# Two mixture-of-experts passes around linear attention with a quantised feed-forward

A Trainium2 kernel in raw Bass, and a series of changes to it. Each change is traced through the code, then its result is given.

The kernel routes 2048 tokens, as 16 tiles of 128 rows in four groups, to eight experts through 23 expert tiles. Pool gathers the rows, PE transposes and multiplies them, ACT applies the ReLU, DVE evacuates PSUM and SP stores the results, which Pool gathers back so that DVE can add them into `x`. The four batches then pass through linear attention and a feed-forward with clipped levels, and `experts(1)` runs a second expert pass on the rows in `pay`. Each engine has its own instruction stream, and hand-placed semaphores such as `xT_ready`, `h_ps`, `hT_ready` and `y_ps` order the engines' uses of the SBUF buffers and of the eight PSUM banks. Several stages overlap: the attention rows of batch 0 are normalised while the last expert tiles still run.

## The inputs

The reference program's inputs, by name, type and shape:

~~~text
L0_attn_x: float32 [4, 512, 128]
L0_attn_ln1_g: float32 [128]
L0_attn_ln1_b: float32 [128]
L0_attn_wq: float32 [128, 128]
L0_attn_wk: float32 [128, 128]
L0_attn_wv: float32 [128, 128]
L0_attn_wo: float32 [128, 128]
L0_attn_ln2_g: float32 [128]
L0_attn_ln2_b: float32 [128]
L0_attn_w1: float32 [128, 512]
L0_attn_w2: float32 [512, 128]
L0_ffn_router_W: float32 [128, 8]
L0_ffn_router_b: float32 [8]
L0_ffn_W1: float32 [8, 128, 512]
L0_ffn_b1: float32 [8, 512]
L0_ffn_W2: float32 [8, 512, 128]
L0_ffn_b2: float32 [8, 128]
~~~

## The kernel

This version passes the check below. Parts that the changes do not touch are left out, as marked.

~~~python
import numpy as np
import concourse.bass as bass
from concourse import mybir
from contextlib import ExitStack
P = 128
D = 128
B = 4
S = 512
TOK = B * S
T = TOK // P
GT = S // P
NG = T // GT
NE = 8
F = 512
FC = F // P
H = 16
DH = D // H
LEVELS = 256
HALF = LEVELS // 2
NT = (TOK + NE * (P - 1)) // P
NV = NG * NE
TPE = TOK // P
TPE_BITS = TPE.bit_length() - 1
UPTO = [(S * (g + 1) + NE * (P - 1)) // P for g in range(NG)]
BACK = {17: (0, 1), 18: (2, 3), 20: (4, 5), 21: (6, 7)}
PICKED = 2 * GT
PARTS = 2
NV1 = PARTS * NE
SURE = (TOK - S - NE * (P - 1) + P - 1) // P
CODES = NE * TPE + 1
ALIGNED = 32
MEAN_AT, RSTD_AT, TOK_AT, LG_AT = D, D + 1, D + 2, D + 4
PW = LG_AT + NE
FILL = CODES * P * PW // P
UNROLL = 8
RING = 4
FIRST = 3
LEAD = 4
AHEAD = UNROLL + 2
UNPACED, STEP, PACED_BACK = 5, 1.53, 2
DEEP = 4
FILL_AT, FILL_PARTS = 10, 4
ROWS_BY_ACT = 4
ROWS_BY_POOL = 3
POOL_ROWS = 2
W2_BY_ACT = 3
H1_BY_POOL = 2
WARM_START, WARM_FRONT, WARM_ROUTE, WARM_GATHER, WARM_STEP, WARM_TAIL = 14, 6, 16, 14, 6, 10
EPS = 1e-5
MAGIC = 1.5 * 2.0 ** 23
W1_AT, B1_AT, B2_AT, W2_AT, EW = 0, F, F + FC, F + FC + D, F + FC + D + FC * D
CW = W2_AT
def bc(ap, shape):
    return ap.broadcast_to(list(shape))
def macaron_kernel(nc, x_d, g1_d, b1_d, wq_d, wk_d, wv_d, wo_d, g2_d, b2_d, w1_d, w2_d,
# ... lines 56 to 58 left out
    ALU, ACT, AX = mybir.AluOpType, mybir.ActivationFunctionType, mybir.AxisListType.X
    x_v = x_d.rearrange("b (p j) d -> p b j d", j=GT)
    xn_scr = nc.dram_tensor("xn_scratch", [TOK, D], f32, kind="Internal").ap()
    xn_scr_v = xn_scr.rearrange("(b p j) d -> p b j d", b=NG, j=GT)
    slot_scr = nc.dram_tensor("slot_scratch", [NT * P, D], f32, kind="Internal").ap()
    slot_scr_v = slot_scr.rearrange("(k p) d -> p k d", p=P)
    row_scr = nc.dram_tensor("row_scratch", [CODES * P, PW], f32, kind="Internal").ap()
# ... lines 66 to 69 left out
    with ctx:
        def sb(name, shape, dt=f32):
            return ctx.enter_context(nc.sbuf_tensor(name, shape, dt))
        def sem(name):
            return ctx.enter_context(nc.semaphore(name))
# ... lines 75 to 177 left out
        bank = [ctx.enter_context(nc.psum_tensor(f"bank{i}", [P, 512], f32)) for i in range(8)]
        x_in = [sem(f"x_in{g}") for g in range(NG)]
        rw_in = sem("rw_in")
        rb_in = sem("rb_in")
        whole_ready = sem("whole_ready")
        eb_in = sem("eb_in")
        w_in = sem("w_in")
        ew_in = sem("ew_in")
        const_ready = sem("const_ready")
        pool_chain = sem("pool_chain")
        dve_chain = sem("dve_chain")
        ebias_ready = sem("ebias_ready")
        rwmean_ps = sem("rwmean_ps")
        rwc_ready = sem("rwc_ready")
# ... lines 192 to 228 left out
        last_ps = sem("last_ps")
        hT_ready = sem("hT_ready")
        y_ps = sem("y_ps")
        y_ready = sem("y_ready")
        y_stored = [sem(f"y_stored{g}") for g in range(NG)]
        w2_in = sem("w2_in")
        yb_in = [sem(f"yb_in{g}") for g in range(NG)]
        a_var = sem("a_var")
        a_log = sem("a_log")
        a_guess = sem("a_guess")
        a_ready = sem("a_ready")
        h1_ready = sem("h1_ready")
        h1_by_pool = sem("h1_by_pool")
# ... lines 242 to 288 left out
        PICKS = [[(0, 2), (2, 2)], [(g, 1) for g in range(NG)]]
        def picks(m, g=NG - 1):
            return m * len(PICKS[0]) + 1 + [first + n > g for first, n in PICKS[m]].index(True)
        LN = [(kind, b) for kind in ("m0", "l", "m1") for b in range(B)]
        LN_AT = {k: i + 1 for i, k in enumerate(LN)}
        def uses(ahead):
            return len(range(ahead, NT, UNROLL))
# ... lines 296 to 312 left out
        def tiles_of(g):
            return UPTO[g] - (UPTO[g - 1] if g else 0)
        def load_w2(eng, experts):
            for e in experts:
                eng.dma_start(ew[:, e, W2_AT:EW].rearrange("p (c d) -> p c d", d=D),
                              ew2_d[e, :, :].rearrange("(c p) d -> p c d", p=P)).then_inc(w2_in, 16)
        def up_bank(k, c):
            return bank[6] if k + 1 == NT and c >= FC // 2 else bank[(2, 3, 7)[k % 3]]
        def ups_before_down(m, k):
            first = k + 2 if m == 0 and k > DEEP else k + 1
            return range(first, min(NT, k + (3 if m == 0 and k >= DEEP else 2)))
        def xn_bank(m, g):
            return 0 if m else g % 2
        def hidden_bank(c):
            return bank[(2, 3, 4, 1)[c]]
        def row_bank(b, j):
            return bank[(7, 6, 1, 3)[j]] if b + 1 == B else bank[6 + b % 2]
        def logits_bank(m, g):
            return 5 if m or g < 2 else 6
        block = ctx.enter_context(nc.Block(no_gpsimd_drain=True))
        @block.sync
        def _(sp):
            for g in range(NG):
# ... lines 336 to 347 left out
            def store_slots(k):
                sp.dma_start(slot_scr_v[:, k, :], ysb[:, k, :]).then_inc(y_stored[group_of(k)], 16)
# ... lines 350 to 361 left out
                    store_slots(k - UNROLL)
                load_weights(t, expert_of(codes[k]))
            for n, k in enumerate(range(NT - UNROLL, NT)):
                sp.wait_ge(y_ready, 1 + k)
                store_slots(k)
                for out, src in attention_weights[2 * n:2 * n + 2]:
                    sp.dma_start(out, src).then_inc(w_in, 16)
            sp.wait_ge(fill_ready, FILL_PARTS)
            sp.wait_ge(yb_in[NG - 1], 16 * GT)
            for at in range(0, FILL, T * D):
                n = min(T * D, FILL - at)
                sp.dma_start(row_fill_v[:, at:at + n], xn[:, :, :].rearrange("p t d -> p (t d)")[:, 0:n]).then_inc(fill_done, 16)
            sp.wait_ge(list_ready, 1)
# ... lines 375 to 396 left out
        def _(pool):
            chain = [0]
            def link(ins):
                chain[0] += 1
                ins.then_inc(pool_chain, 1)
                pool.wait_ge(pool_chain, chain[0])
            g = nc.gpsimd
            g.memset(ident[:, :], 0.0).then_inc(pool_chain, 1)
# ... lines 405 to 419 left out
            g.memset(mhalf[:, :, :], -0.5).then_inc(const_ready, 1)
            pool.wait_ge(pool_chain, chain[0])
            g.affine_select(out=ident[:, :], in_=ident[:, :], compare_op=ALU.not_equal, fill=1.0, base=0,
                            pattern=[[-1, P]], channel_multiplier=1).then_inc(const_ready, 1)
# ... lines 424 to 445 left out
            def first_rstd(n):
                ts = slice(n * GT, (n + 1) * GT)
                pool.wait_ge(stats_ready, n + 1)
                link(g.tensor_scalar(vin[:, n % 2, :, 0:1], mv[:, ts, 1:2], 1.0, EPS, ALU.mult, ALU.add))
                g.tensor_tensor(out=rstd[:, ts, 0:1], in0=vin[:, n % 2, :, 0:1], in1=mhalf[:, :, 0:1], op=ALU.pow
                                ).then_inc(rstd_ready, 1)
            def normaliser(at):
                kind, n = LN[at]
                pool.wait_ge(stats_ready, at + 1)
                a, ts = at % 2, slice(n * GT, (n + 1) * GT)
                v = pay[:, ts, RSTD_AT:RSTD_AT + 1] if kind == "m1" else mv[:, ts, 1:2]
                g.tensor_scalar(vin[:, a, :, 0:1], v, 1.0, EPS, ALU.mult, ALU.add).then_inc(pool_chain, 1)
                chain[0] += 1
                if kind == "m1":
                    pool.wait_ge(pool_chain, chain[0])
                    g.tensor_tensor(out=v, in0=vin[:, a, :, 0:1], in1=mhalf[:, :, 0:1], op=ALU.pow).then_inc(rstd_ready, 1)
                    return
                if kind == "l":
                    g.tensor_scalar(nmean[:, a, :, :], mv[:, ts, 0:1], -1.0, None, ALU.mult).then_inc(pool_chain, 1)
                    chain[0] += 1
                    pool.wait_ge(pool_chain, chain[0])
                    link(g.tensor_tensor(out=rstd[:, ts, 0:1], in0=vin[:, a, :, 0:1], in1=mhalf[:, :, 0:1], op=ALU.pow))
                    g.tensor_tensor(out=shift[:, ts, 0:1], in0=rstd[:, ts, 0:1], in1=nmean[:, a, :, :],
                                    op=ALU.mult).then_inc(rstd_ready, 1)
                    return
                pool.wait_ge(pool_chain, chain[0])
                g.tensor_tensor(out=rstd[:, ts, 0:1], in0=vin[:, a, :, 0:1], in1=mhalf[:, :, 0:1], op=ALU.pow
                                ).then_inc(rstd_ready, 1)
            end_selectors()
            pool.wait_ge(const_ready, 2)
            for n in range(NG):
                first_rstd(n)
# ... lines 478 to 493 left out
            last.then_inc(xn_by_pool, 1)
            pool.wait_ge(rf_ready, 1)
            for t in range(T - ROWS_BY_ACT - ROWS_BY_POOL, T - ROWS_BY_ACT):
                g.tensor_scalar(inr[:, t, :], rowid[:, :], rf[:, t:t + 1], token1[:, t:t + 1], ALU.is_equal, ALU.mult
                                ).then_inc(inr_by_pool, 1)
            for m_, pat in ((bmask[:, :, :], [[-DH, H], [0, DH]]), (hmask[:, :], [[-DH, H]])):
                link(g.affine_select(out=m_, in_=m_, compare_op=ALU.is_ge, fill=0.0, base=0,
                                     pattern=pat, channel_multiplier=1))
                g.affine_select(out=m_, in_=m_, compare_op=ALU.is_ge, fill=0.0, base=DH - 1,
                                pattern=[[-s_, n_] for s_, n_ in pat], channel_multiplier=-1).then_inc(const_ready, 1)
            g.memset(pay[:, :, TOK_AT + 1:LG_AT], 0.0).then_inc(pay_ready, 1)
            g.iota(pay[:, :, TOK_AT:TOK_AT + 1].bitcast(i32).squeeze(2).rearrange("p (b j) -> p b j", j=GT),
                   [[S, NG], [1, GT]], base=0, channel_multiplier=GT).then_inc(pay_ready, 1)
            g.memset(vx[:, :, :, D:D + 1], 1.0).then_inc(ones_ready, 1)
            def paced(n):
                half = max(0, int(STEP * n)) - 1
                pool.wait_ge(xg_T, GT + half // 2)
                if half % 2:
                    pool.wait_ge(h_ps, GT - 1 + half // 2)
            def move_rows():
                def gather(k):
# ... lines 515 to 517 left out
                for b in range(NG):
                    pool.wait_ge(xn_stored[b], 16)
                pool.wait_ge(src_ready, 1)
                for k in range(NT):
                    if k >= UNPACED:
                        paced(k - UNPACED)
                    gather(k)
                    if FILL_AT <= k < FILL_AT + FILL_PARTS:
                        ts = slice((k - FILL_AT) * GT, (k - FILL_AT + 1) * GT)
                        g.memset(xn[:, ts, :], 1.0).then_inc(fill_ready, 1)
                pool.wait_ge(posu_ready, 1)
            def bring_back(group, j):
                t = group * GT + j
                if j == 0:
                    pool.wait_ge(y_stored[group], 16 * tiles_of(group))
                if group < PACED_BACK:
                    paced(NT - UNPACED + t)
                elif group + 1 < NG:
                    pool.wait_ge(y_ready, min(NT - 1, UPTO[group] + 1 + j))
                g.indirect_dma_start(out=Yg[:, t, :], out_offset=None, in_=slot_scr[0:UPTO[group] * P, :],
                                     in_offset=bass.IndirectOffsetOnAxis(ap=posu[:, t:t + 1], axis=0)
                                     ).then_inc(yb_in[group], 16)
            def first_rows(b):
                pool.wait_ge(a_ready, b + 1)
                pool.wait_ge(h1T_ps, b - 1)
                for t in range(b * GT, b * GT + H1_BY_POOL):
                    last = g.tensor_scalar(h1[:, b % 2, t % GT, :], x[:, t, :], rstd[:, t, 1:2], shift[:, t, 1:2],
                                           ALU.mult, ALU.add)
                last.then_inc(h1_by_pool, 1)
            def second_rows(b):
                pool.wait_ge(rstd_ready, LN_AT["l", b])
                if b == 0:
                    pool.wait_ge(h1T_ps, 3)
                else:
                    pool.wait_ge(h2T_ps, b - 1)
                for t in range(b * GT, (b + 1) * GT):
                    last = g.tensor_scalar(h1[:, b % 2, t % GT, :], xi[:, t, :], rstd[:, t, 0:1], shift[:, t, 0:1],
                                           ALU.mult, ALU.add)
                last.then_inc(h2_by_pool, 1)
            def residuals(b):
                if b % 2 == 0:
                    pool.wait_ge(h2_by_pool, 1 + b // 2)
                else:
                    pool.wait_ge(h2_ready, 1 + b // 2)
                g.tensor_tensor(out=xi[:, b * GT:(b + 1) * GT, :], in0=xi[:, b * GT:(b + 1) * GT, :],
                                in1=x[:, b * GT:(b + 1) * GT, :], op=ALU.add).then_inc(res_ready, 1)
            def scatter_rows(b, part=range(GT)):
                pool.wait_ge(pos_ready, b + 1)
                for j in part:
                    t = b * GT + j
                    g.indirect_dma_start(out=row_scr, out_offset=bass.IndirectOffsetOnAxis(ap=posu1[:, t:t + 1], axis=0),
                                         in_=pay[:, t, :], in_offset=None).then_inc(scattered[b], 16)
            def store_rows():
                for k in range(NT):
                    t = Tile(k)
                    pool.wait_ge(o_ready, k + 1)
                    g.indirect_dma_start(
                        out=out_rows, in_=ysb[:, k, :], in_offset=None, bounds_check=TOK - 1, oob_is_err=False,
                        out_offset=bass.IndirectOffsetOnAxis(ap=Xp[:, t.ahead, TOK_AT:TOK_AT + 1].bitcast(u32), axis=0)
                        ).then_inc(out_done[t.ahead], 16)
            move_rows()
            for b in range(B):
                for j in range(GT):
                    bring_back(b, j)
            pool.wait_ge(w_in, 16 * 10)
            g.tensor_scalar(gb[:, 2:4], gb[:, 2:4], 10.0, None, ALU.mult).then_inc(gb_ready, 1)
            first_rows(2)
            g.tensor_scalar(ew[:, :, B1_AT:W2_AT], ew[:, :, B1_AT:W2_AT], 0.5, None, ALU.mult).then_inc(b2_halved, 1)
            first_rows(3)
            normaliser(LN_AT["l", 0] - 1)
            second_rows(0)
# ... lines 589 to 596 left out
            residuals(B - 1)
            pool.wait_ge(fill_done, 16 * len(range(0, FILL, T * D)))
            for b in range(1, B):
                ahead_of = GT // 2 if b + 1 < B else 1
# ... lines 601 to 606 left out
        def _(act):
            A = nc.scalar.activation
# ... lines 609 to 619 left out
            def chances(k):
                t = Tile(k)
                act.wait_ge(xp_in[t.ahead], 16 * (1 + t.round))
                A(ex1[:, t.ahead, :], Xp[:, t.ahead, LG_AT:PW], ACT.Exp).then_inc(ex1_ready, 1)
            def experts(m):
                for k in range(NT):
                    t = Tile(k)
                    if k + 1 < NT:
                        act.wait_ge(h_ps, m * (NT - 1) + 1 + t.k)
                    for c in range(FC):
                        if k + 1 == NT and c % 2 == 0:
                            act.wait_ge(last_ps, m * FC // 2 + 1 + c // 2)
                        last = A(hT[:, t.slot, c * P:(c + 1) * P], up_bank(k, c)[:, c * P:(c + 1) * P],
                                 ACT.Relu, scale=0.5 if m else 1.0, bias=ewc[t.ahead][:, B1_AT + c:B1_AT + c + 1])
                    last.then_inc(hT_ready, 1)
                    if m == 1:
                        chances(k)
                    elif k == NT - 3:
                        guess_rstd(0)
                    elif k == NT - 2:
                        normal1(0, range(2))
                    elif k == NT - 1:
                        normal1(0, range(2, GT))
            def normal1(b, part=range(GT)):
                act.wait_ge(a_ready, b + 1)
                for j in part:
                    t = b * GT + j
                    last = A(h1[:, b % 2, j, :], x[:, t, :], ACT.Identity, scale=rstd[:, t, 1:2], bias=shift[:, t, 1:2])
                if part[-1] == GT - 1:
                    last.then_inc(h1_ready, 1)
            def guess_rstd(b):
                ts = slice(b * GT, (b + 1) * GT)
                act.wait_ge(a_var, 2 * (b + 1))
                A(alog[:, ts, :], avar[:, ts, :], ACT.Ln).then_inc(a_log, 1)
                act.wait_ge(a_log, b + 1)
                A(aguess[:, ts, :], alog[:, ts, :], ACT.Exp, scale=-0.5).then_inc(a_guess, 1)
# ... lines 656 to 666 left out
            def row_hits():
                act.wait_ge(const_ready, 12)
                act.wait_ge(rf_ready, 1)
                for n, t in enumerate(range(T - ROWS_BY_ACT, T)):
                    last = A(off_row[:, n, :], rowid[:, :], ACT.Abs, scale=-1.0, bias=rf[:, t:t + 1])
                last.then_inc(off_ready, 1)
                act.wait_ge(off_ready, 1)
                for n, t in enumerate(range(T - ROWS_BY_ACT, T)):
                    A(inr[:, t, :], off_row[:, n, :], ACT.Relu, scale=minus_token1[:, t:t + 1], bias=token1[:, t:t + 1]
                      ).then_inc(inr_by_act, 1)
# ... lines 677 to 685 left out
            store_xn(3)
            store_xn(POOL_ROWS)
            exponentials()
            row_hits()
            load_w2(act, range(NE - W2_BY_ACT, NE))
            experts(0)
            act.wait_ge(w_in, 16 * 10)
            act.wait_ge(ones_ready, 1)
            def norm1(b):
                act.wait_ge(h1T_ps, b + 1)
                A(h1T[:, b % 2, :], bank[0][:, :], ACT.Identity, scale=gb[:, 0:1], bias=gb[:, 1:2]
                  ).then_inc(h1T_ready, 1)
            def attention_input(b):
                act.wait_ge(a_ready, b + 1)
                for t in range(b * GT, (b + 1) * GT):
                    last = A(xi[:, t, :], x[:, t, :], ACT.Identity, scale=rstd[:, t, 0:1], bias=shift[:, t, 0:1])
# ... lines 702 to 716 left out
            def normal2(b):
                act.wait_ge(rstd_ready, LN_AT["l", b])
                for t in range(b * GT, (b + 1) * GT):
                    last = A(h1[:, b % 2, t % GT, :], xi[:, t, :], ACT.Identity, scale=rstd[:, t, 0:1], bias=shift[:, t, 0:1])
                last.then_inc(h2_ready, 1)
            def norm2(b):
# ... lines 723 to 725 left out
                A(h1T[:, b % 2, :], bank[0][:, :], ACT.Identity, scale=gb[:, 2:3], bias=gb[:, 3:4]
                  ).then_inc(h2T_ready, 1)
            def lookup(b, chunks=range(FC)):
                for c in chunks:
                    act.wait_ge(level_ready, b * FC + c + 1)
                    A(actT[:, b % 2, c, :], level[:, c, :], ACT.Gelu_apprx_tanh, scale=0.1).then_inc(act_ready, 1)
            def take_att(b):
# ... lines 733 to 782 left out
        def _(pe):
            mm = nc.tensor.matmul
            def keep_warm(n):
                for _ in range(n):
                    mm(bank[2][:, :], ones_bf[:, :], bc(ones_bf[:, :].unsqueeze(1), [P, 4, P]), start=True, stop=True)
            pe.wait_ge(const_ready, 2)
            keep_warm(5)
            def turn_xn(m, g):
                if m == 0:
                    pe.wait_ge(x_in[g], 16)
                else:
                    pe.wait_ge(x3_ready, g + 1)
                    pe.wait_ge(h2T_ready, B)
                if g >= 2 - m:
                    pe.wait_ge(xnT_ready, m * NG + g - 1 + m)
                for j in range(GT):
                    t = g * GT + j
                    last = nc.tensor.transpose(bank[xn_bank(m, g)][:, j * P:(j + 1) * P],
                                               pay[:, t, 0:D] if m else x[:, t, :], ident[:, :])
                last.then_inc(xnT_ps, 1)
            def turn_last(j):
                pe.wait_ge(x3_ready, NG + j)
                if j == 0:
                    pe.wait_ge(xnT_ready, 2 * NG - 1)
                turned = nc.tensor.transpose(bank[0 if j < 2 else 4][:, j * P:(j + 1) * P],
                                             pay[:, T - GT + j, 0:D], ident[:, :])
                if j % 2 == 1:
                    turned.then_inc(xnT_ps, 1)
# ... lines 811 to 827 left out
            def ranks():
                R = bank[3]
# ... lines 830 to 867 left out
            def ranks1(b):
                ts = slice(b * GT, (b + 1) * GT)
                R = bank[5][:, GT * NE:2 * GT * NE]
# ... lines 871 to 907 left out
            def sources():
                pe.wait_ge(inq_ready, 1)
                for t in range(T):
                    if t < T - ROWS_BY_ACT - ROWS_BY_POOL:
                        pe.wait_ge(inr_ready, t + 1)
                    elif t < T - ROWS_BY_ACT:
                        pe.wait_ge(inr_by_pool, t + 1 - (T - ROWS_BY_ACT - ROWS_BY_POOL))
                    else:
                        pe.wait_ge(inr_by_act, t + 1 - (T - ROWS_BY_ACT))
                    last = mm(bank[4][:, 0:NT], inr[:, t, :], inq[:, t, :], start=t == 0, stop=t == T - 1)
                last.then_inc(src_ps, 1)
            def turn_first():
                pe.wait_ge(h1_ready, 1)
                for j in range(GT):
                    last = nc.tensor.transpose(bank[0][:, j * P:(j + 1) * P], h1[:, 0, j, :], ident[:, :])
                last.then_inc(h1T_ps, 1)
            def experts(m, e):
                def turn(k):
                    t = Tile(k)
                    if m == 0:
                        pe.wait_ge(g_in[t.ahead], 16 * (1 + t.round))
                    else:
                        pe.wait_ge(xg_ready, t.k + 1)
                    nc.tensor.transpose(bank[t.parity][:, 0:P], Xg[:, t.ahead, :], ident[:, :]).then_inc(xg_T, 1)
                def up(k):
                    t = Tile(k)
                    pe.wait_ge(ewc_in[t.ahead], 16 * (m * uses(t.ahead) + 1 + t.round))
                    pe.wait_ge(xT_ready, m * NT + 1 + t.k)
                    for c in range(FC):
                        last = mm(up_bank(k, c)[:, c * P:(c + 1) * P], ewc[t.ahead][:, c * P:(c + 1) * P],
                                  xT[:, t.slot, :], start=True, stop=True)
                        if k + 1 == NT and c % 2 == 1:
                            last.then_inc(last_ps, 1)
                    if k + 1 < NT:
                        last.then_inc(h_ps, 1)
                def down(k):
                    t = Tile(k)
                    pe.wait_ge(hT_ready, m * NT + 1 + t.k)
                    if m == 0 and k == 0:
                        pe.wait_ge(w2_in, 16 * NE)
                    if k + 2 - m >= NT:
                        pe.wait_ge(o_ready if m else y_ready, t.k - 1)
                    for c in range(FC):
                        last = mm(bank[4 + t.parity][:, 0:D], hT[:, t.slot, c * P:(c + 1) * P],
                                  ew[:, bass.ds(e[k], 1), W2_AT + c * D:W2_AT + (c + 1) * D].squeeze(1), start=c == 0, stop=c == FC - 1)
                    last.then_inc(y_ps, 1)
                turn(0)
                keep_warm(2 if m else 1)
                up(0)
                turn(1)
                for k in range(NT):
                    for n in ups_before_down(m, k):
                        if n + 1 < NT:
                            turn(n + 1)
                        up(n)
                    if m == 0 and k + 1 == NT:
                        turn_first()
                    down(k)
# ... lines 966 to 969 left out
            for g in range(NG):
# ... lines 971 to 975 left out
                if g == 1:
                    pe.wait_ge(eb_in, 16)
                    nc.tensor.transpose(bank[7][:, 0:NE * FC], eb1r[:, :], ident[0:NE * FC, 0:NE * FC]).then_inc(eb1_T, 1)
            ranks()
            tile_list()
            keep_warm(5)
            pe.wait_ge(eid_ready, 1)
            e = load_list(pe, eid[0:1, 0:NT], NE - 1)
            sources()
            keep_warm(11)
            experts(0, e)
            pe.wait_ge(w_in, 16 * 10)
            keep_warm(2)
            def turn1(b):
                if b == 1:
                    pe.wait_ge(h1_by_dve, 1)
                else:
                    pe.wait_ge(h1_by_pool, b - 1)
                    pe.wait_ge(h1_ready, b)
                for j in range(GT):
                    last = nc.tensor.transpose(bank[0][:, j * P:(j + 1) * P], h1[:, b % 2, j, :], ident[:, :])
                last.then_inc(h1T_ps, 1)
            def keys_values(b):
                pe.wait_ge(h1T_ready, b + 1)
                if b >= 1:
                    pe.wait_ge(v_out, b)
                for bk, at, done in ((3, 0, k_ps), (4, D, v_ps)):
                    if b == 0 and bk == 4:
                        pe.wait_ge(y_ready, NT)
                    for j in range(GT):
                        last = mm(bank[bk][:, j * D:(j + 1) * D], h1T[:, b % 2, j * P:(j + 1) * P],
                                  wkv[:, at:at + D], start=True, stop=True)
                    last.then_inc(done, 1)
# ... lines 1009 to 1046 left out
                    pe.wait_ge(h2T_ready, b)
                for j in range(GT):
                    last = nc.tensor.transpose(bank[0][:, j * P:(j + 1) * P], h1[:, b % 2, j, :], ident[:, :])
                last.then_inc(h2T_ps, 1)
            def up2(b, chunks=range(FC)):
                pe.wait_ge(h2T_ready, b + 1)
                for c in chunks:
                    n = b * FC + c
                    if b >= 1:
                        pe.wait_ge(level_ready, n - FC + 1)
                    mm(hidden_bank(c)[:, :], w1[:, c * P:(c + 1) * P], h1T[:, b % 2, :], start=True, stop=True
                       ).then_inc(u_ps, 1)
            def down2(b):
                if b >= 2:
                    pe.wait_ge(x3_ready, 3 if b + 1 == B else b - 1)
                pe.wait_ge(act_ready, (b + 1) * FC)
                for j in range(GT):
                    if j == 1 and b >= 1:
                        logits(1, b - 1)
                    if j == GT - 1 and b >= 1:
                        ranks1(b - 1)
                        if b + 1 == B:
                            turn_last(0)
                            turn_last(1)
                    for c in range(FC):
                        last = mm(row_bank(b, j)[:, j * P:(j + 1) * P], actT[:, b % 2, c, j * P:(j + 1) * P],
                                  w2[:, c, :], start=c == 0, stop=c == FC - 1)
                    if j + 1 == GT or b + 1 == B:
                        last.then_inc(w2_ps, 1)
            for b in range(B):
                keys_values(b)
                queries(b)
                if b == 0:
                    turn1(1)
# ... lines 1081 to 1119 left out
        def _(dve):
            chain = [0]
            v = nc.vector
            def link(ins):
                chain[0] += 1
                ins.then_inc(dve_chain, 1)
                dve.wait_ge(dve_chain, chain[0])
            def later(ins):
                chain[0] += 1
                ins.then_inc(dve_chain, 1)
                return chain[0]
            def statistics(kind, n, src, at=mv):
                for j in range(GT):
                    last = v.bn_stats(stat[:, j, :], src[:, n * GT + j, :])
                link(last)
                for j in range(GT):
                    last = v.bn_aggr(at[:, n * GT + j, :], stat[:, j, :])
                last.then_inc(stats_ready, 1)
                dve.wait_ge(stats_ready, LN_AT[kind, n])
            def pick(m, g, n=1):
                ts, nt = slice(g * GT, (g + n) * GT), n * GT
                lg_at = pay[:, ts, LG_AT:PW] if m else lg[:, ts, :]
                scale = pay[:, ts, RSTD_AT:RSTD_AT + 1] if m else rstd[:, ts, 0:1]
                dve.wait_ge(logits_ps, m * NG + g + n)
                dve.wait_ge(rstd_ready, LN_AT[f"m{m}", g + n - 1])
                link(v.tensor_tensor(out=lg_at,
                                     in0=bank[logits_bank(m, g)][:, 0:nt * NE].rearrange("p (t e) -> p t e", e=NE),
                                     in1=bc(scale, [P, nt, NE]), op=ALU.mult))
                link(v.tensor_tensor(out=lg_at, in0=lg_at,
                                     in1=bc(rb[:, :].unsqueeze(1), [P, nt, NE]), op=ALU.add))
                link(v.tensor_reduce(lmax[:, ts], lg_at, AX, ALU.max))
                v.tensor_tensor(out=lg_at, in0=lg_at, in1=bc(lmax[:, ts].unsqueeze(2), [P, nt, NE]),
                                op=ALU.subtract).then_inc(lg_ready, 1)
                dve.wait_ge(lg_ready, picks(m, g))
                if m == 0 and g == 0:
                    dve.wait_ge(const_ready, 3)
                link(v.scalar_tensor_tensor(out=key[:, ts, :], in0=lg_at, scalar=0.0,
                                            in1=bc(prefer[:, :].unsqueeze(1), [P, nt, NE]),
                                            op0=ALU.is_ge, op1=ALU.mult))
                link(v.tensor_reduce(kmax[:, ts], key[:, ts, :], AX, ALU.max))
                v.tensor_tensor(out=oh[:, ts, :], in0=key[:, ts, :], in1=bc(kmax[:, ts].unsqueeze(2), [P, nt, NE]),
                                op=ALU.is_equal).then_inc(oh_ready, 1)
# ... lines 1162 to 1166 left out
            def row_hits(tiles):
                for t in tiles:
                    v.tensor_scalar(inr[:, t, :], rowid[:, :], rf[:, t:t + 1], token1[:, t:t + 1],
                                    ALU.is_equal, ALU.mult).then_inc(inr_ready, 1)
# ... lines 1171 to 1178 left out
            def route():
# ... lines 1180 to 1186 left out
                R = bank[3]
# ... lines 1188 to 1195 left out
                qf_done = later(v.tensor_scalar(qf[:, :], qf[:, :], MAGIC, MAGIC, ALU.add, ALU.subtract))
                dve.wait_ge(dve_chain, qf_done)
                v.scalar_tensor_tensor(out=rf[:, :], in0=qf[:, :], scalar=-float(P), in1=pos[:, :],
                                       op0=ALU.mult, op1=ALU.add).then_inc(rf_ready, 1)
# ... lines 1200 to 1215 left out
            def place(b):
                ts = slice(b * GT, (b + 1) * GT)
                R = bank[5][:, GT * NE:2 * GT * NE].rearrange("p (t e) -> p t e", e=NE)
                dve.wait_ge(rank1_ps, b + 1)
                link(v.tensor_tensor(out=v3[:, ts, :], in0=R, in1=oh[:, ts, :], op=ALU.mult))
                with nc.allow_low_precision(reason="a sum of one whole number below 2 to the 14 and zeros"):
                    v.tensor_reduce(posu1[:, ts], v3[:, ts, :], AX, ALU.add).then_inc(pos_ready, 1)
                if b + 1 < NG:
                    with nc.allow_low_precision(reason="sums of up to 16 ones"):
                        v.tensor_reduce(ohsum[:, :], oh[:, 0:(b + 1) * GT, :].rearrange("p t e -> p e t"), AX, ALU.add
                                        ).then_inc(ohsum_ready, 1)
            def take_hits():
                dve.wait_ge(hits_ps, 2)
                v.tensor_copy(hits[:, :], bank[6][:, NT:NT + 1]).then_inc(hits_ready, 1)
# ... lines 1230 to 1239 left out
            def experts(m):
                def take_x(k):
                    t = Tile(k)
                    dve.wait_ge(xg_T, m * NT + 1 + t.k)
                    v.tensor_copy(xT[:, t.slot, :], bank[t.parity][:, 0:P]).then_inc(xT_ready, 1)
                def take_y(k):
                    t = Tile(k)
                    dve.wait_ge(y_ps, m * NT + 1 + t.k)
                    if m == 0:
                        v.tensor_tensor(out=ysb[:, t.k, :], in0=bank[4 + t.parity][:, 0:D],
                                        in1=ewc[t.ahead][:, B2_AT:W2_AT], op=ALU.add).then_inc(y_ready, 1)
                    else:
                        dve.wait_ge(dve_chain, rest_done[k])
                        v.scalar_tensor_tensor(out=ysb[:, k, :], in0=bank[4 + t.parity][:, 0:D],
                                               scalar=gate1[:, k:k + 1], in1=ysb[:, k, :], op0=ALU.mult, op1=ALU.add
                                               ).then_inc(o_ready, 1)
                def normal(k):
                    t = Tile(k)
                    dve.wait_ge(xp_in[t.ahead], 16 * (1 + t.round))
                    if k >= UNROLL:
                        dve.wait_ge(xg_T, NT + 1 + k - UNROLL)
                    v.tensor_scalar(Xg[:, t.ahead, :], Xp[:, t.ahead, 0:D], Xp[:, t.ahead, MEAN_AT:MEAN_AT + 1],
                                    Xp[:, t.ahead, RSTD_AT:RSTD_AT + 1], ALU.subtract, ALU.mult).then_inc(xg_ready, 1)
                rest_done = {}
                def rest_of_rows(k):
                    t = Tile(k)
                    dve.wait_ge(ex1_ready, k + 1)
                    link(v.tensor_reduce(sum1[:, k:k + 1], ex1[:, t.ahead, :], AX, ALU.add))
                    link(v.reciprocal(gate1[:, k:k + 1], sum1[:, k:k + 1]))
                    rest_done[k] = later(v.scalar_tensor_tensor(
                        out=ysb[:, k, :], in0=ewc[t.ahead][:, B2_AT:W2_AT], scalar=gate1[:, k:k + 1],
                        in1=Xp[:, t.ahead, 0:D], op0=ALU.mult, op1=ALU.add))
                if m == 1:
                    normal(0)
                take_x(0)
                if m == 1:
                    normal(1)
                take_x(1)
                if m == 1:
                    normal(2)
                for k in range(NT):
                    if m == 1 and k + 3 < NT:
                        normal(k + 3)
                    for n in ups_before_down(m, k):
                        if n + 1 < NT:
                            take_x(n + 1)
                    if m == 1:
                        rest_of_rows(k)
                    take_y(k)
                    if m == 0 and k == 19:
                        finish_rstd(0)
                    if m == 0 and k in BACK:
                        take_back(BACK[k])
            def take_back(tiles):
                g = tiles[0] // GT
                if tiles[0] % GT == 0:
                    dve.wait_ge(yb_in[g], 16 * GT)
                for t in tiles:
                    x_done = v.scalar_tensor_tensor(out=x[:, t, :], in0=Yg[:, t, :], scalar=gate[:, t:t + 1],
                                                    in1=x[:, t, :], op0=ALU.mult, op1=ALU.add)
                link(x_done)
                for t in tiles:
                    stat_done = v.bn_stats(stat[:, t % GT, :], x[:, t, :])
                if (tiles[-1] + 1) % GT == 0:
                    link(stat_done)
                    first_variances(g)
# ... lines 1306 to 1317 left out
            def finish_rstd(b):
                ts = slice(b * GT, (b + 1) * GT)
                dve.wait_ge(a_guess, b + 1)
                link(v.scalar_tensor_tensor(out=astep[:, :, :], in0=aguess[:, ts, :], scalar=-0.5, in1=aguess[:, ts, :],
                                            op0=ALU.mult, op1=ALU.mult))
                link(v.tensor_tensor(out=astep[:, :, :], in0=astep[:, :, :], in1=avar[:, ts, :], op=ALU.mult))
                link(v.scalar_tensor_tensor(out=rstd[:, ts, :], in0=astep[:, :, :], scalar=1.5, in1=aguess[:, ts, :],
                                            op0=ALU.add, op1=ALU.mult))
                v.scalar_tensor_tensor(out=shift[:, ts, :], in0=rstd[:, ts, :], scalar=-1.0,
                                       in1=bc(mv[:, ts, 0:1], [P, GT, 2]), op0=ALU.mult, op1=ALU.mult).then_inc(a_ready, 1)
            def combine(g):
                dve.wait_ge(yb_in[g], 16 * GT)
                for t in range(g * GT, (g + 1) * GT):
                    last = v.scalar_tensor_tensor(out=x[:, t, :], in0=Yg[:, t, :], scalar=gate[:, t:t + 1],
                                                  in1=x[:, t, :], op0=ALU.mult, op1=ALU.add)
                link(last)
            def begin0(g):
# ... lines 1335 to 1362 left out
            def second_batch_rows():
                dve.wait_ge(a_ready, 2)
                for t in range(GT, 2 * GT):
                    last = v.tensor_scalar(h1[:, 1, t - GT, :], x[:, t, :], rstd[:, t, 1:2], shift[:, t, 1:2],
                                           ALU.mult, ALU.add)
                last.then_inc(h1_by_dve, 1)
            def phi_k(b):
                s = b % 2
# ... lines 1371 to 1400 left out
            def residual(b):
                dve.wait_ge(wo_ps, b + 1)
                dve.wait_ge(xi_ready, b + 1)
                xb = xi[:, b * GT:(b + 1) * GT, :]
                v.tensor_tensor(out=xb, in0=bank[6][:, :].rearrange("p (t d) -> p t d", d=D), in1=xb, op=ALU.add
                                ).then_inc(x2_ready, 1)
            def begin2(b):
                dve.wait_ge(x2_ready, b + 1)
                statistics("l", b, xi)
            def quantise(b, chunks=range(FC)):
                for c in chunks:
                    n = b * FC + c
                    dve.wait_ge(u_ps, n + 1)
                    if b >= 1:
                        dve.wait_ge(act_ready, n - FC + 1)
                    v.tensor_scalar(level[:, c, :], hidden_bank(c)[:, :], -float(HALF), HALF - 1.0, ALU.max, ALU.min
                                    ).then_inc(level_ready, 1)
            finish_rstd(1)
            second_batch_rows()
# ... lines 1420 to 1445 left out
            begin2(2)
            divide(3)
            quantise(0, range(3))
            residual(3)
            begin2(3)
            quantise(0, range(3, FC))
            for b in range(B - 1):
                quantise(b + 1)
                if b >= 1:
                    pick(1, b - 1)
                    place(b - 1)
                dve.wait_ge(w2_ps, b + 1)
                dve.wait_ge(res_ready, b + 1)
                v.tensor_tensor(out=pay[:, b * GT:(b + 1) * GT, 0:D],
                                in0=bank[6 + b % 2][:, :].rearrange("p (t d) -> p t d", d=D),
                                in1=xi[:, b * GT:(b + 1) * GT, :], op=ALU.add).then_inc(x3_ready, 1)
                dve.wait_ge(x3_ready, b + 1)
                statistics("m1", b, pay[:, :, 0:D], pay[:, :, MEAN_AT:RSTD_AT + 1])
            def last_rows(j):
                t = T - GT + j
                dve.wait_ge(w2_ps, B + j)
                v.tensor_tensor(out=pay[:, t, 0:D], in0=row_bank(B - 1, j)[:, j * P:(j + 1) * P], in1=xi[:, t, :], op=ALU.add
                                ).then_inc(x3_ready, 1)
                dve.wait_ge(x3_ready, B + j)
                return later(v.bn_stats(stat[:, j, :], pay[:, t, 0:D]))
            dve.wait_ge(res_ready, B)
            last_rows(0)
            pick(1, NG - 2)
            last_rows(1)
            place(NG - 2)
            last_rows(2)
            dve.wait_ge(dve_chain, last_rows(3))
            for j in range(GT):
                last = v.bn_aggr(pay[:, T - GT + j, MEAN_AT:RSTD_AT + 1], stat[:, j, :])
            last.then_inc(stats_ready, 1)
            dve.wait_ge(stats_ready, LN_AT["m1", B - 1])
            pick(1, NG - 1)
            take_hits()
            place(NG - 1)
            list_tiles()
            experts(1)
_INS = ['L0_attn_x', 'L0_attn_ln1_g', 'L0_attn_ln1_b', 'L0_attn_wq', 'L0_attn_wk', 'L0_attn_wv', 'L0_attn_wo',
        'L0_attn_ln2_g', 'L0_attn_ln2_b', 'L0_attn_w1', 'L0_attn_w2', 'L0_ffn_router_W', 'L0_ffn_router_b',
        'L0_ffn_W1', 'L0_ffn_b1', 'L0_ffn_W2', 'L0_ffn_b2']
_OUTS = [((B, S, D), 'float32')]
def kernel(**inputs):
# ... lines 1492 to 1497 left out
    for name in _INS:
        a = _np.ascontiguousarray(inputs[name])
        arrays[f"in_{name}_dram"] = a
        args.append(nc.dram_tensor(f"in_{name}_dram", a.shape, _mybir.dt.from_np(a.dtype), kind="ExternalInput").ap())
    for i, (shape, dtype) in enumerate(_OUTS):
        dt = _mybir.dt.from_np(_np.dtype(dtype))
        args.append(nc.dram_tensor(f"out_{i}_dram", shape, dt, kind="ExternalOutput").ap())
# ... lines 1505 to 1509 left out
~~~

## The check

Each version is built for the chip and then run in the instruction-level simulator with its race detector on. The run must end, and the outputs must be finite and agree with the reference within bounds. A version can fail by a data race (a PSUM bank conflict among them), a semaphore race, a deadlock, NaN or inf, wrong values, a read of memory that it has not written, or a refusal by the build. The simulator fills memory that was never written with NaN and refuses most reads of bytes that still belong to an earlier tile.

## Change 1, to the kernel above

~~~diff
--- before.py
+++ after.py
@@ -232,7 +232,8 @@
         y_ready = sem("y_ready")
         y_stored = [sem(f"y_stored{g}") for g in range(NG)]
         w2_in = sem("w2_in")
-        yb_in = [sem(f"yb_in{g}") for g in range(NG)]
+        yb_pair = [sem(f"yb_pair{n}") for n in range(PACED_BACK * GT // 2)]
+        yb_in = {g: sem(f"yb_in{g}") for g in range(PACED_BACK, NG)}
         a_var = sem("a_var")
         a_log = sem("a_log")
         a_guess = sem("a_guess")
@@ -536,7 +537,7 @@
                     pool.wait_ge(y_ready, min(NT - 1, UPTO[group] + 1 + j))
                 g.indirect_dma_start(out=Yg[:, t, :], out_offset=None, in_=slot_scr[0:UPTO[group] * P, :],
                                      in_offset=bass.IndirectOffsetOnAxis(ap=posu[:, t:t + 1], axis=0)
-                                     ).then_inc(yb_in[group], 16)
+                                     ).then_inc(yb_pair[t // 2] if group < PACED_BACK else yb_in[group], 16)
             def first_rows(b):
                 pool.wait_ge(a_ready, b + 1)
                 pool.wait_ge(h1T_ps, b - 1)
@@ -634,18 +635,16 @@
                     last.then_inc(hT_ready, 1)
                     if m == 1:
                         chances(k)
-                    elif k == NT - 3:
+                    elif k == NT - 2:
                         guess_rstd(0)
-                    elif k == NT - 2:
-                        normal1(0, range(2))
                     elif k == NT - 1:
-                        normal1(0, range(2, GT))
+                        normal1(0, range(GT // 2))
             def normal1(b, part=range(GT)):
                 act.wait_ge(a_ready, b + 1)
                 for j in part:
                     t = b * GT + j
                     last = A(h1[:, b % 2, j, :], x[:, t, :], ACT.Identity, scale=rstd[:, t, 1:2], bias=shift[:, t, 1:2])
-                if part[-1] == GT - 1:
+                if part[-1] == (GT // 2 if b == 0 else GT) - 1:
                     last.then_inc(h1_ready, 1)
             def guess_rstd(b):
                 ts = slice(b * GT, (b + 1) * GT)
@@ -918,6 +917,7 @@
                 last.then_inc(src_ps, 1)
             def turn_first():
                 pe.wait_ge(h1_ready, 1)
+                pe.wait_ge(h1_by_dve, 1)
                 for j in range(GT):
                     last = nc.tensor.transpose(bank[0][:, j * P:(j + 1) * P], h1[:, 0, j, :], ident[:, :])
                 last.then_inc(h1T_ps, 1)
@@ -988,7 +988,7 @@
             keep_warm(2)
             def turn1(b):
                 if b == 1:
-                    pe.wait_ge(h1_by_dve, 1)
+                    pe.wait_ge(h1_by_dve, 2)
                 else:
                     pe.wait_ge(h1_by_pool, b - 1)
                     pe.wait_ge(h1_ready, b)
@@ -1285,15 +1285,15 @@
                             take_x(n + 1)
                     if m == 1:
                         rest_of_rows(k)
+                    if m == 0 and k in BACK:
+                        take_back(BACK[k])
                     take_y(k)
                     if m == 0 and k == 19:
                         finish_rstd(0)
-                    if m == 0 and k in BACK:
-                        take_back(BACK[k])
+                        first_batch_rows()
             def take_back(tiles):
                 g = tiles[0] // GT
-                if tiles[0] % GT == 0:
-                    dve.wait_ge(yb_in[g], 16 * GT)
+                dve.wait_ge(yb_pair[tiles[0] // 2], 16 * len(tiles))
                 for t in tiles:
                     x_done = v.scalar_tensor_tensor(out=x[:, t, :], in0=Yg[:, t, :], scalar=gate[:, t:t + 1],
                                                     in1=x[:, t, :], op0=ALU.mult, op1=ALU.add)
@@ -1325,6 +1325,11 @@
                                             op0=ALU.add, op1=ALU.mult))
                 v.scalar_tensor_tensor(out=shift[:, ts, :], in0=rstd[:, ts, :], scalar=-1.0,
                                        in1=bc(mv[:, ts, 0:1], [P, GT, 2]), op0=ALU.mult, op1=ALU.mult).then_inc(a_ready, 1)
+            def first_batch_rows():
+                dve.wait_ge(a_ready, 1)
+                for t in range(GT // 2, GT):
+                    last = v.tensor_scalar(h1[:, 0, t, :], x[:, t, :], rstd[:, t, 1:2], shift[:, t, 1:2], ALU.mult, ALU.add)
+                last.then_inc(h1_by_dve, 1)
             def combine(g):
                 dve.wait_ge(yb_in[g], 16 * GT)
                 for t in range(g * GT, (g + 1) * GT):
~~~

The change gives groups 0 and 1 one `yb_pair` semaphore per two tiles, runs `take_back` before `take_y`, moves `guess_rstd(0)` one tile later and splits the first batch's `h1` rows between `normal1` and `first_batch_rows`. Two things are to be checked: whether `finish_rstd(0)` at `k == 19` can get `a_guess` without a circular wait, and whether `h1_ready` and `h1_by_dve` cover every `h1` row their waiters read.

`guess_rstd(0)` now follows ACT's ReLU of tile 21, since `NT` is 23, and waits for `a_var` 2. `take_back((2, 3))`, which calls `first_variances(0)`, runs in DVE iteration 18. The ReLU of tile 21 needs `h_ps` 22 from `up(21)`, which PE issues in iteration 19 ahead of `down(19)`. That needs `xT_ready` 22, from `take_x(21)` in DVE iteration 18. The gathers behind `yb_pair[1]` are paced at `xg_T` 19 and `h_ps` 18, both from PE iteration 15. While DVE waits in `finish_rstd(0)`, everything ACT needs is already issued, so no circle closes.

At tile 22 `normal1(0, range(GT // 2))` writes rows 0 and 1; `part[-1]` is 1, so `h1_ready` becomes 1. `first_batch_rows` writes rows 2 and 3 after `a_ready` 1 and raises `h1_by_dve` to 1. `turn_first` waits for both counts before it reads the four rows, and neither needs `down(22)`, which stands behind it. `second_batch_rows` raises `h1_by_dve` to 2, and `turn1(1)` now asks for 2, so the first increment cannot release it early.

Verdict: it passes the check.

Result: the version passed the check.

## Change 2, on top of change 1

~~~diff
--- before.py
+++ after.py
@@ -22,7 +22,7 @@
 TPE = TOK // P
 TPE_BITS = TPE.bit_length() - 1
 UPTO = [(S * (g + 1) + NE * (P - 1)) // P for g in range(NG)]
-BACK = {17: (0, 1), 18: (2, 3), 20: (4, 5), 21: (6, 7)}
+BACK = {18: (0, 1), 19: (2, 3), 21: (4, 5), 22: (6, 7)}
 PICKED = 2 * GT
 PARTS = 2
 NV1 = PARTS * NE
@@ -635,10 +635,12 @@
                     last.then_inc(hT_ready, 1)
                     if m == 1:
                         chances(k)
+                    elif k == NT - 3:
+                        guess_rstd(0)
                     elif k == NT - 2:
-                        guess_rstd(0)
+                        normal1(0, range(2))
                     elif k == NT - 1:
-                        normal1(0, range(GT // 2))
+                        normal1(0, range(2, GT))
             def normal1(b, part=range(GT)):
                 act.wait_ge(a_ready, b + 1)
                 for j in part:
~~~

The change moves each `BACK` entry one tile later, moves `guess_rstd(0)` back to `NT - 3`, and has `normal1` run on rows 0–1 at `NT - 2` and rows 2–3 at `NT - 1`. Two things are to be checked: whether `guess_rstd(0)` can obtain `a_var` there without a circular wait, and whether all writes to `h1[:, 0]` are ordered against each other and before `turn_first`.

`first_variances(0)` is called by `take_back((2, 3))`, now in DVE iteration 19 ahead of `take_y(19)`. `guess_rstd(0)` follows ACT's ReLU of tile 20. DVE enters iteration 19 after `take_y(18)`, which needs nothing of ACT past the ReLU of tile 18, and the `yb_pair[1]` gathers are paced at `xg_T` 19 and `h_ps` 18, from PE iteration 15. None of this lies behind the `a_var` wait on ACT, so no circle forms.

At tile 21 `normal1(0, range(2))` writes rows 0 and 1 and raises `h1_ready`. At tile 22 `normal1(0, range(2, GT))` writes rows 2 and 3, which `first_batch_rows` on DVE still writes too. Each side waits for `a_ready` 1, raised before either write, and ACT's `experts(0)` has no wait on `h1_by_dve`. The two writes of `h1` row 2 are unordered.

`turn_first` also reads rows 2 and 3 unordered with ACT, but behind `h1_by_dve`, so DVE's write is the earlier partner. Both engines compute the same `x * rstd + shift`, so the two results agree up to rounding; the check's ordering rule is broken all the same.

Verdict: it fails with a data race.

Result: the version failed with a data race.

~~~text
RaceCondition: Single-core race (core 0)
WRITE(h1) without proper synchronization with prior op WRITE(h1) which is DVE instruction #146, but this WRITE is only synchronized with DVE instructions through #145.
Prior Instruction I-4741 : DVE TensorScalarPtr wait:S[a_ready]>=1 out=[dt.float32@h1_set+256:[[1024, 128], [1, 128]]] in=[dt.float32@x_set+256:[[2048, 128], [1, 128]], dt.float32@rstd_set+5:[[32, 128], [1, 1]], dt.float32@shift_set+5:[[32, 128], [1, 1]]] op0=AluOpType.mult reverse0=False op1=AluOpType.add reverse1=False apply_transpose=False is_tensor_scalar_addr=False is_scalar_tensor_tensor=False is_tensor_tensor_scan=False negate_second_output=False 
[cut]
~~~

## Change 3, on top of change 1

~~~diff
--- before.py
+++ after.py
@@ -22,7 +22,7 @@
 TPE = TOK // P
 TPE_BITS = TPE.bit_length() - 1
 UPTO = [(S * (g + 1) + NE * (P - 1)) // P for g in range(NG)]
-BACK = {17: (0, 1), 18: (2, 3), 20: (4, 5), 21: (6, 7)}
+BACK = {18: (0, 1), 19: (2, 3), 21: (4, 5), 22: (6, 7)}
 PICKED = 2 * GT
 PARTS = 2
 NV1 = PARTS * NE
~~~

The change moves each `BACK` entry one tile later, so that `take_back` runs at tiles 18, 19, 21 and 22. Two things are to be checked: whether the first batch's `take_back` and variances are complete before `guess_rstd(0)` and `finish_rstd(0)` use them, and whether the `yb_pair` wait at tile 22 can be met without anything that follows it on the same engine.

`take_back((0, 1))` runs in DVE iteration 18 behind `yb_pair[0]` at 32, and `take_back((2, 3))` in iteration 19 behind `yb_pair[1]` at 32. The latter ends in `first_variances(0)` and stands before `take_y(19)` and `finish_rstd(0)`. ACT's `guess_rstd(0)` waits for `a_var` 2, and `finish_rstd(0)` for `a_guess` 1. The guess follows the ReLU of tile 21, which needs `up(21)` in PE iteration 19; that needs `take_x(21)`, done in DVE iteration 18. The group is complete before either use, and ACT can answer while DVE waits.

In iteration 22 `yb_pair[3]` needs Pool's gathers of tiles 6 and 7. The stricter pace, `paced(25)`, gives `half` = 37: `xg_T` 22 and `h_ps` 21, from `turn(21)` and `up(20)` in PE iteration 18. `y_stored[1]` counts slots 11 to 14, whose `take_y` calls are long past. Gathers of groups 2 and 3, with their later waits, are queued behind these on Pool. `take_y(22)`, which follows the wait, is no part of the chain, so the wait is met.

Verdict: it passes the check.

Result: the version passed the check.
